# A change to a kernel

A Trainium2 kernel in raw Bass. Each change is traced through the code before it is run; then its result is given, and at the end why.

## The inputs

From the reference program:

~~~python
kernel_name = 'mk_adaln_d2_jaxref_r8_f68f57'
~~~

The reference program's inputs, by name, type and shape:

~~~text
L0_attn_hidden_states: float32 [2, 1024, 128]
L0_attn_Wq: float32 [1024, 128]
L0_attn_Wk: float32 [256, 128]
L0_attn_Wv: float32 [256, 128]
L0_attn_Wo: float32 [128, 1024]
L0_ffn_gate_w: float32 [32, 128]
L0_ffn_w1: float32 [32, 128, 96]
L0_ffn_w3: float32 [32, 128, 96]
L0_ffn_w2: float32 [32, 96, 128]
L0_ffn_e_bias: float32 [32]
L0_c: float32 [2, 128]
L0_wmod: float32 [128, 768]
L1_attn_W_q: float32 [128, 128]
L1_attn_b_q: float32 [128]
L1_attn_W_k: float32 [128, 128]
L1_attn_b_k: float32 [128]
L1_attn_W_v: float32 [128, 128]
L1_attn_b_v: float32 [128]
L1_attn_W_o: float32 [128, 128]
L1_attn_b_o: float32 [128]
L1_ffn_ln1_w: float32 [128]
L1_ffn_ln2_w: float32 [128]
L1_ffn_Wq: float32 [128, 128]
L1_ffn_bq: float32 [128]
L1_ffn_Wk: float32 [128, 32]
L1_ffn_bk: float32 [32]
L1_ffn_Wv: float32 [128, 32]
L1_ffn_bv: float32 [32]
L1_ffn_qn_w: float32 [8]
L1_ffn_kn_w: float32 [8]
L1_ffn_Wg: float32 [8, 8]
L1_ffn_bg: float32 [8]
L1_ffn_Wo: float32 [128, 128]
L1_ffn_bo: float32 [128]
L1_ffn_Wr: float32 [128, 8]
L1_ffn_br: float32 [8]
L1_ffn_W1: float32 [8, 128, 512]
L1_ffn_b1: float32 [8, 512]
L1_ffn_W2: float32 [8, 256, 128]
L1_ffn_b2: float32 [8, 128]
L1_c: float32 [2, 128]
L1_wmod: float32 [128, 768]
~~~

## The kernel

This version passes the check below. Parts that the changes do not touch are left out, as marked.

~~~python
from contextlib import ExitStack
import numpy as np
import concourse.bass as bass
from concourse import mybir
F32 = mybir.dt.float32
F32R = mybir.dt.float32r
BF16 = mybir.dt.bfloat16
U32 = mybir.dt.uint32
ALU = mybir.AluOpType
ACT = mybir.ActivationFunctionType
AX = mybir.AxisListType.X
P = 128
B, S, D = 2, 1024, 128
T = B * S
NT = T // P
NC = T // 512
TPB = S // P
CPB = S // 512
# ... lines 19 to 24 stand in the diff
def column(ap, n, inner):
    return ap.unsqueeze(2).broadcast_to((P, n, inner))
# ... lines 27 to 29 left out
        for ch in range(qt // 4 + 1):
# ... lines 31 to 35 left out
def stage_load(nc, k, a):
    with ExitStack() as c:
        sem = lambda n: c.enter_context(nc.semaphore(n))
        sb = lambda n, s, d=F32: c.enter_context(nc.sbuf_tensor(n, s, d))
        loaded, silu_done, mod_done, chain, masks_ready = (sem("ld_loaded"), sem("ld_silu"), sem("ld_mod"),
                                                           sem("ld_chain"), sem("ld_masks"))
# ... lines 42 to 48 stand in the diff
            (halves[:, :, :], a["halves"]), (cT[:, :, :], a["cT"]), (wmod[:, 0, :], a["wmod"][:, 0, :]), (k.ident[:, :], a["ident"]),
            (masks[:, :, :], a["masks"]), (wmod[:, 1, :], a["wmod"][:, 1, :]),
            (k.x[:, :, :], a["x"].rearrange("b (t p) d -> p (b t) d", p=P)), (k.wv0[:, :], a["wv0"]),
# ... lines 52 to 58 stand in the diff
            (k.wo1[:, :], a["wo1"]), (k.wr[:, :], a["wr"]), (k.b2[:, :], a["b2"]),
        ]
        k.n_params = len(later)
        with nc.Block() as block:
            @block.sync
# ... lines 64 to 69 stand in the diff
            def _(pool):
                nc.gpsimd.memset(k.y[:, :], 0.0)
            @block.scalar
            def _(act):
                act.wait_ge(loaded, 16 * len(first))
                nc.scalar.activation(sig[:, :, :], cT[:, :, :], ACT.Sigmoid).then_inc(silu_done, 1)
            @block.tensor
            def _(pe):
                pe.wait_ge(chain, 2)
                for layer in range(2):
                    for j in range(6):
                        last = nc.tensor.matmul(k.bank(layer)[:, 2 * j:2 * j + 2], wmod[:, layer, j * D:(j + 1) * D],
                                                cT[:, layer, :], start=True, stop=True)
                last.then_inc(mod_done, 1)
            @block.vector
            def _(dve):
                n = [0]
                def link(ins):
                    n[0] += 1
                    ins.then_inc(chain, 1)
                    dve.wait_ge(chain, n[0])
# ... lines 91 to 112 left out
                link(nc.vector.tensor_scalar(big, big, 0.25, None, ALU.max))
                link(nc.vector.tensor_scalar(sign, g, 0.0, 2.0, ALU.is_ge, ALU.mult))
                link(nc.vector.scalar_tensor_tensor(out=g, in0=sign, scalar=-1.0, in1=big,
# ... lines 116 to 122 stand in the diff
    k.ln_used.turns = used.turns + (NC if y is not None else 0)
    k.ln_used.tiles = used.tiles + (NT if tiles else 0)
    st, mv, std, rs, nb = k.ln_st, k.ln_mv, k.ln_std, k.ln_rs, k.ln_nb
    xn = k.tmp0
    sq = k.tmp1_flat
    width = tiles[1] if tiles else 0
    def chunk(ap, ch):
        return ap[:, ch * 512:(ch + 1) * 512]
    def four(ch):
        return slice(4 * ch, 4 * ch + 4)
    with nc.Block() as block:
        if y is None:
            @block.sync
            def _(sp):
                sp.wait_ge(k.params_ld, 16 * k.n_params)
        @block.tensor
        def _(pe):
# ... lines 140 to 146 left out
            def turn_back(ch):
                pe.wait_ge(xn_dve, used.all + ch + 1)
                pe.wait_ge(xn_act, used.all + ch + 1)
# ... lines 150 to 153 left out
            def use(ch):
                w = tiles[0]
                if y is not None and ch == 0:
# ... lines 157 to 169 stand in the diff
                for ch in range(NC):
# ... lines 171 to 178 left out
        def _(dve):
            n = [k.ln_links]
            def link(ins):
                n[0] += 1
                ins.then_inc(chain, 1)
                dve.wait_ge(chain, n[0])
# ... lines 185 to 232 left out
        def _(act):
            def deviation(ch):
                t4 = four(ch)
                act.wait_ge(spread, used.all + ch + 1)
                nc.scalar.activation(std[:, t4], mv[:, t4, 1], ACT.Sqrt, bias=k.eps[:, 0:1]).then_inc(stds, 1)
            def centre(ch):
                act.wait_ge(ready, used.all + ch + 1)
# ... lines 240 to 243 left out
            def out(ch):
                b = ch // CPB
# ... lines 246 to 258 stand in the diff
                    pre(act, ch).then_inc(scaled, 1)
# ... lines 260 to 270 left out
            out(2)
# ... lines 272 to 280 stand in the diff
    hd = 64
# ... lines 282 to 309 left out
    with ExitStack() as c:
        sem = lambda n: c.enter_context(nc.semaphore(name + n))
# ... lines 312 to 315 left out
        q_hi, v_done, m_ready = sem("q_hi"), sem("v_done"), sem("m_ready")
# ... lines 317 to 323 stand in the diff
        m_set = sem("m_set")
# ... lines 325 to 329 left out
        def score_banks(slot):
            first = 2 + 2 * (slot % 2)
# ... lines 332 to 338 left out
        block = c.enter_context(nc.Block())
# ... lines 340 to 562 left out
        def _(sp):
            def load(group):
                kv, par = divmod(group, B)
                if group >= 2:
                    sp.wait_ge(q_hi, NPROJ * (group - 1))
                sp.dma_start(k.wqk[:, par, :], wqk[kv]).then_inc(in_ld[par], 16)
# ... lines 569 to 572 left out
            def rows(group, last):
                row = k.qB[group % 2][hd:hd + 1, :, :].bitcast(F32).rearrange("o h q -> o (h q)")
# ... lines 575 to 584 left out
            def spread(g):
                sp.wait_ge(rec_done, g)
                sp.wait_ge(on_done, REP * g)
# ... lines 588 to 599 stand in the diff
                    spread(g)
                if g + 1 < G:
                    copy_q(g + 1)
                    rows(g + 1, base(g) + NPREP - 1)
                if g:
                    sp.wait_ge(w_free, base(g) + (LAST_FIN + 3 if g + 1 < G else NFIN - 1 + 3))
# ... lines 606 to 612 left out
def stage_attention8(nc, k, name, q_dram, k_dram, o_dram, oT):
    G = NKV * B
    hd = D // NH
    scale = float(hd) ** -0.5
    TERMS = 4 * hd
    CT = P // REP
    UNITS = [(0, kt) for kt in range(4)] + [(1, kt) for kt in range(TPB)]
    NU = len(UNITS)
# ... lines 621 to 659 left out
        last = NU * (G - 1) + 1
# ... lines 661 to 664 left out
    with ExitStack() as c:
        sem = lambda n: c.enter_context(nc.semaphore(name + n))
        s_full, p_done, masked, pv_done = sem("s_full"), sem("p_done"), sem("masked"), sem("pv_done")
        x_full, x_free, folded, turned = sem("x_full"), sem("x_free"), sem("folded"), sem("turned")
        o_copied = sem("o_copied")
        in_ld = [sem("in_ld0"), sem("in_ld1"), sem("in_ld2")]
# ... lines 671 to 676 left out
        Q = [k.qA[0][:, 0:2, :], k.qA[0][:, 2:4, :], k.qA[1][:, 0:2, :]]
# ... lines 678 to 687 left out
        with nc.Block() as block:
# ... lines 689 to 835 left out
            def _(pool):
                nc.gpsimd.memset(k.qA[1][:, :, :].bitcast(F32), 0.0).then_inc(cleared, 1)
                pool.wait_ge(cleared, 1)
                for at in (TERMS, 64 + TERMS):
                    ins = nc.gpsimd.memset(kOne[2][at:at + 1, :].bitcast(F32), 1.0)
                ins.then_inc(cleared, 1)
                for n in range(STEPS):
                    if on_diagonal(n):
                        lo = unit_lo(n)
                        pool.wait_ge(p_done, first_score[n + 1])
                        tile = probs(n)[:, :, lo:lo + P]
                        nc.gpsimd.affine_select(tile, tile, [[0, REP], [1, P]], ALU.is_ge, 0.0, base=0,
                                                channel_multiplier=-1).then_inc(masked, 1)
            @block.sync
            def _(sp):
# ... lines 851 to 909 left out
                sp.wait_ge(o_st, 16 * REP * (G - 1))
                sp.dma_start(oT[:, 0:S], o_dram[:, :, 0:S].rearrange("h d q -> (h d) q")).then_inc(oT_ld, 16)
                gather_sums(G - 1)
                spread(G - 1)
                store(G - 1)
# ... lines 915 to 991 stand in the diff
        ld_up = [sem("ldu0"), sem("ldu1")]
        ld_dn = [sem("ldd0"), sem("ldd1")]
# ... lines 994 to 1000 stand in the diff
        prepared = sem("prepared")
        wUp = sb("wUp", [P, 2, 2 * MT * M])
# ... lines 1003 to 1010 stand in the diff
        wH = [wf[:, par * UP:(par + 1) * UP] for par in range(2)]
        wL = [wf[:, (2 + par) * UP:(3 + par) * UP] for par in range(2)]
        dH = [k.kH[par][0:M, 0:MT * D] for par in range(2)]
        dL = [k.kH[par][0:M, S // 2:S // 2 + MT * D] for par in range(2)]
# ... lines 1015 to 1018 left out
        def acc(ch):
            return k.bank(4 + ch)
# ... lines 1021 to 1028 left out
        with nc.Block() as block:
            @block.sync
            def _(sp):
                def one(x, e):
                    return x[bass.ds(e, 1)].rearrange("o p n -> (o p) n")
# ... lines 1034 to 1036 left out
                def load_down(e, par):
                    sp.dma_start(wD[0:M, par, :], one(wd, e)).then_inc(ld_dn[par], 16)
                def load(e, par):
                    for q in range(parts):
                        sp.dma_start(k.cb[q * M // parts:(q + 1) * M // parts, par, :],
                                     comb_dram[bass.ds(parts * e + q, 1), :].broadcast_to((M // parts, T)))\
                            .then_inc(ld[par], 16)
                    if bias is not None:
                        sp.dma_start(bi[:, par, :], one(bias, e)).then_inc(ld[par], 16)
# ... lines 1046 to 1052 stand in the diff
                        sp.wait_ge(w_low, 2 * (2 * j + par - 1))
                        load_up(2 * j + par, par)
                        load_down(2 * j + par, par)
                        sp.wait_ge(f_full, JOBS * (2 * j + par - 1))
                        load(2 * j + par, par)
            @block.tensor
            def _(pe):
                def up(e, par, i):
# ... lines 1061 to 1066 stand in the diff
                        at = half_ab * MT * M + m * M
                        for r, (w, h) in enumerate(((wH, hH), (wH, hL), (wL, hH))):
                            ins = nc.tensor.matmul(bank[0:M, :], w[par][:, at:at + M], h[:, cols],
                                                   start=(r == 0), stop=(r == 2))
                    ins.then_inc(up_full, 1)
                def down(e, par, i):
                    ch, m = divmod(i, MT)
                    if i == 0:
                        pe.wait_ge(w_low, 2 * e + 2)
# ... lines 1076 to 1078 left out
                    for r, (w, f) in enumerate(((dH, fH), (dH, fL), (dL, fH))):
                        ins = nc.tensor.matmul(acc(ch), w[par][:, m * D:(m + 1) * D], f[0:M, i % 2, :],
# ... lines 1081 to 1093 stand in the diff
                            up(e, par, i + 2)
                        elif not last:
# ... lines 1096 to 1103 left out
            def _(act):
                def split(e, par, half):
                    act.wait_ge(ld_up[par], 32 * (half + 1))
                    nc.scalar.copy(wH[par], wUp[:, par, :]).then_inc(w_high, 1)
                def split_down(e, par, half):
                    act.wait_ge(ld_dn[par], 16 * (half + 1))
                    nc.scalar.copy(dH[par], wD[0:M, par, :]).then_inc(w_high, 1)
                def high(n, i):
# ... lines 1112 to 1129 stand in the diff
                        ga, gb = up_banks(i)
                        if bias is None:
                            ins = nc.scalar.activation(k.gate[0:M, i % 2, :], ga[0:M, :], ACTF)
                        else:
                            ins = nc.scalar.activation(k.gate[0:M, i % 2, :], gb[0:M, :], ACTF,
                                                       bias=bi[0:M, par, MT + m:MT + m + 1])
# ... lines 1136 to 1140 left out
                if b2 is None:
                    for ch in range(NC):
                        act.wait_ge(a_free, 2 + JOBS * (E - 1) + MT * (ch + 1))
                        finish(act, ch, acc(ch))
            @block.gpsimd
# ... lines 1146 to 1160 stand in the diff
                dve.sem_inc(a_free, 2)
                def low(n, i):
# ... lines 1163 to 1175 stand in the diff
                        dve.wait_ge(s_full, n + 1)
                        ga, gb = up_banks(i)
                        gate = k.gate[0:M, i % 2, :]
                        mul = k.gmul[0:M, i % 2, :]
                        if bias is None:
                            nc.vector.tensor_tensor(mul, gb[0:M, :], gate, ALU.mult).then_inc(up_free, 1)
                        else:
                            nc.vector.scalar_tensor_tensor(out=mul, in0=ga[0:M, :], scalar=bi[0:M, par, m:m + 1],
                                                           in1=gate, op0=ALU.add, op1=ALU.mult).then_inc(up_free, 1)
# ... lines 1185 to 1192 stand in the diff
                    dve.wait_ge(prepared, NC)
                    for ch in range(NC):
                        dve.wait_ge(a_free, 2 + JOBS * (E - 1) + MT * (ch + 1))
                        finish(dve, ch, acc(ch))
def stage_linear(nc, k, hT, y):
    with ExitStack() as c:
        sem = lambda n: c.enter_context(nc.semaphore("lin" + n))
        sb = lambda n, s, d=F32: c.enter_context(nc.sbuf_tensor("lin" + n, s, d))
        ones, proj, taken, decayed, kv_full, kv_ready, q_turned, qT_ready = (
            sem(n) for n in ("ones", "proj", "taken", "decayed", "kv_full", "kv_ready", "q_turned", "qT_ready"))
        out_full, den_done, o_copied, rec_done, o_ready, o_turned, oT_ready, y_full = (
            sem(n) for n in ("out_full", "den_done", "o_copied", "rec_done", "o_ready", "o_turned", "oT_ready",
                             "y_full"))
# ... lines 1206 to 1297 left out
def stage_rope(nc, k, qkv, q_dram, k_dram):
    HQK = NH + NKV
    hd = D // NH
    with ExitStack() as c:
        sem = lambda n: c.enter_context(nc.semaphore("rope" + n))
        sb = lambda n, s, d=F32: c.enter_context(nc.sbuf_tensor("rope" + n, s, d))
        chain, rotated, sq_ready, var_ready, std_ready, ready, turned, high, low, stored, padded = (
            sem(n) for n in ("chain", "rotated", "sq", "var", "std", "ready", "turned", "high", "low", "stored", "padded"))
        r = k.rope_out
        sq = k.rope_sq
        ms = sb("ms", [P, 3, NT * HQK])
        tiles = lambda b: slice(b * TPB, (b + 1) * TPB)
# ... lines 1310 to 1316 left out
                def link(ins):
                    n[0] += 1
                    ins.then_inc(chain, 1)
                    dve.wait_ge(chain, n[0])
# ... lines 1321 to 1371 left out
            def _(pe):
                for t in range(NT):
                    if t % TPB == 0:
                        pe.wait_ge(ready, t // TPB + 1)
                    cols = slice((t % 4) * P, (t % 4 + 1) * P)
                    nc.tensor.transpose(k.bank(t // 4)[:, cols], r[:, t, 0:D], k.ident[:, :])
                    ins = nc.tensor.transpose(k.bank(4 + t // 4)[0:32, cols], r[:, t, D:D + 32], k.ident[:, :])
                    if t % 4 == 3:
                        ins.then_inc(turned, 1)
            @block.gpsimd
            def _(pool):
                nc.gpsimd.memset(k.VP[:, :, :, hd:hd + 1], 1.0)
                nc.gpsimd.memset(k.VP[:, :, :, hd + 1:], 0.0).then_inc(padded, 1)
                pool.wait_ge(padded, 1)
                nc.gpsimd.memset(k.qA[0][:, :, :].bitcast(F32), 0.0)
                for stack in (k.kL[0], k.kL[1], k.kH[0], k.kH[1]):
                    ins = nc.gpsimd.memset(stack[:, :].bitcast(F32), 0.0)
                ins.then_inc(padded, 1)
                pool.wait_ge(padded, 2)
                for at in (4 * hd, 64 + 4 * hd):
                    for p in range(2):
                        nc.gpsimd.memset(k.kH[p][at:at + 1, :].bitcast(F32), 1.0)
            @block.sync
            def _(sp):
                for b in range(B):
                    sp.wait_ge(low, 2 * CPB * (b + 1))
                    for part in range(2):
                        cols = slice(part * T + b * S, part * T + (b + 1) * S)
                        for copy in range(2):
                            at = (2 * part + copy) * hd
                            sp.dma_start(k_dram[:, at:at + hd, b * S:(b + 1) * S],
                                         kh[:, cols].bitcast(F32)).then_inc(stored, 16)
                            at = (2 * copy + part) * hd
                            sp.dma_start(q_dram[:, at:at + hd, b * S:(b + 1) * S],
                                         qh[:, cols].bitcast(F32)).then_inc(stored, 16)
                sp.wait_ge(stored, 16 * 8 * B)
def stage_gate(nc, k, hT, oT, h2T, ln, w, bias, logits):
    g = sq = k.tmp1_flat
    E = logits.shape[2]
    with ExitStack() as c:
        sem = lambda n: c.enter_context(nc.semaphore("gate" + n))
        gate_full, gated, prod, out_full, updated = (sem(n) for n in ("full", "gated", "prod", "out", "updated"))
        sums_full, diag_ready, r_full, chain = (sem(n) for n in ("sums", "diag", "rows", "chain"))
        squared, r_std, r_ready = k.ln_sems[13:16]
        def chunk(ap, ch):
            return ap[:, ch * 512:(ch + 1) * 512]
        def by_tile(ch):
            return k.bank(ch)[:, 0:64].rearrange("p (t n) -> p t n", t=4)
        with nc.Block() as block:
# ... lines 1421 to 1455 left out
            def _(act):
                for ch in range(NC):
                    act.wait_ge(gate_full, ch + 1)
                    nc.scalar.activation(chunk(g, ch), k.bank(ch), ACT.Sigmoid, bias=k.col("bg")).then_inc(gated, 1)
                for ch in range(NC):
                    act.wait_ge(updated, ch + 1)
                    nc.scalar.activation(chunk(sq, ch), chunk(hT, ch), ACT.Square).then_inc(squared, 1)
                    act.wait_ge(sums_full, ch + 1)
                    nc.scalar.activation(k.rms_std[:, 4 * ch:4 * ch + 4], by_tile(ch)[:, :, E], ACT.Sqrt,
                                         bias=k.eps[:, 1:2], scale=1.0 / D).then_inc(r_std, 1)
            @block.vector
            def _(dve):
                n = [0]
                def link(ins):
                    n[0] += 1
                    ins.then_inc(chain, 1)
                    dve.wait_ge(chain, n[0])
# ... lines 1473 to 1506 left out
                scale_chunk(2)
# ... lines 1508 to 1514 stand in the diff
            @block.tensor
            def _(pe):
                for t in range(NT):
                    ins = nc.tensor.transpose(k.bank(t // 4)[:, (t % 4) * P:(t % 4 + 1) * P],
                                              y[:, t * P:(t + 1) * P], k.ident[:, :])
                    if t % 4 == 3:
                        ins.then_inc(turned, 1)
            @block.vector
            def _(dve):
                for ch in range(NC):
                    dve.wait_ge(turned, used.turns + ch + 1)
                    t4 = slice(4 * ch, 4 * ch + 4)
                    nc.vector.tensor_tensor(k.x[:, t4, :], k.bank(ch).rearrange("p (t d) -> p t d", t=4),
                                            k.x[:, t4, :], ALU.add).then_inc(added, 1)
            @block.sync
            def _(sp):
                for ch in range(NC):
# ... lines 1532 to 1538 stand in the diff
    k = Core()
    with ExitStack() as c:
        sb = lambda n, s, d=F32: c.enter_context(nc.sbuf_tensor(n, s, d))
        k.ps = c.enter_context(nc.psum_tensor("ps", [P, 8 * 512], F32))
        k.bank = lambda i: k.ps[:, i * 512:(i + 1) * 512]
        k.x = sb("x_res", [P, NT, D])
        k.hT = sb("hT", [P, T])
        k.y = sb("y", [P, T])
        k.cT = k.y
# ... lines 1548 to 1553 left out
        k.rB = sb("rB", [P, REP * S])
# ... lines 1555 to 1562 left out
        k.cb = shared[:, 0:4 * S].rearrange("p (s q) -> p s q", s=2)
        k.gate = PTf[:, 0:S].rearrange("p (s q) -> p s q", s=2)
        k.gmul = PTf[:, S:2 * S].rearrange("p (s q) -> p s q", s=2)
        k.hid = shared[:, 6 * S:7 * S].rearrange("p (s q) -> p s q", s=2)
# ... lines 1567 to 1569 left out
        k.oU_flat = oUf[:, 0:T]
# ... lines 1571 to 1577 left out
        k.wqk = sb("wqk", [P, 2, 3 * P])
# ... lines 1579 to 1584 left out
        k.ident = sb("ident", [P, P])
        k.ident_bf = sb("ident_bf", [P, P], BF16)
        k.masks = sb("masks", [P, 2, P], BF16)
        k.halves = sb("halves", [P, 2, 2, P], BF16)
# ... lines 1589 to 1595 stand in the diff
        k.rows = sb("rows", [P, sum(n for _, n in ROWS)])
        k.one_col = sb("one_col", [P, 1])
        k.ones = sb("ones", [P, P])
# ... lines 1599 to 1606 stand in the diff
        k.lin_wo = sb("lin_wo", [P, D])
# ... lines 1608 to 1611 left out
        k.b2 = sb("b2", [8, D])
        k.logits = sb("logits", [P, NT, 32])
        starts = {}
        at = 0
# ... lines 1616 to 1618 left out
        k.row = lambda nme: k.rows[:, starts[nme][0]:starts[nme][0] + starts[nme][1]]
        k.col = lambda nme: k.cols[:, COLS.index(nme):COLS.index(nme) + 1]
        k.mod_col = lambda layer, j, b: k.mod[:, layer, j, b:b + 1]
        dram = lambda n, s: nc.dram_tensor(n, s, F32, kind="Internal").ap()
        comb0, comb1 = dram("comb0", (96, T)), dram("comb1", (8, T))
        q_dram, k_dram = dram("q_split", (NH, 32, T)), dram("k_split", (NKV, 32, T))
# ... lines 1625 to 1634 stand in the diff
        def store_v(dve, t, bank):
# ... lines 1636 to 1641 left out
        def store_logits(E, bias):
            def store(dve, t, bank):
                o = k.logits[:, t, 0:E]
                if bias is None:
                    return nc.vector.tensor_copy(o, bank)
# ... lines 1647 to 1656 stand in the diff
            return nc.vector.scalar_tensor_tensor(out=ffn_qkv[:, t, :], in0=bank, scalar=k.rms_r[:, t:t + 1],
                                                  in1=k.row("ffn_b"), op0=ALU.mult, op1=ALU.add)
        stage_ln(nc, k, "n3", k.hT, m1(4), m1(3), k.y, None, (k.ffn_w[:, :], 192, store_qkv), rms=k.col("ln1"))
        stage_rope(nc, k, ffn_qkv, q_dram, k_dram)
# ... lines 1661 to 1667 stand in the diff
        def finish1(dve, ch, acc):
# ... lines 1669 to 1675 stand in the diff
    i = np.arange(P)
    hd = D // NH
    masks = np.zeros((P, 2, P), f)
# ... lines 1679 to 1682 left out
    for part in range(2):
        rows = slice(part * 64, (part + 1) * 64)
        halves[:, 0, part, :] = np.tile(np.eye(P, dtype=f)[rows], (2, 1))
        halves[:, 1, part, :] = np.tile(masks[rows, 1, :], (2, 1))
    dec = np.exp(-pos / f(S)).astype(f).reshape(TPB, P).T
    inv = (1.0 / f(10000.0) ** (np.arange(0, hd, 2, dtype=f) / f(hd))).astype(f)
# ... lines 1689 to 1697 stand in the diff
def packed(w):
    return w.transpose(1, 0, 2).reshape(D, 24, P).transpose(1, 0, 2)
def layout(inp):
    g = {n: np.asarray(v) for n, v in inp.items()}
    t = lambda n: g[n].T
    cols = {"lin_bo": g["L1_attn_b_o"], "bg": np.tile(g["L1_ffn_bg"], NH), "ffn_bo": g["L1_ffn_bo"],
            "ln1": g["L1_ffn_ln1_w"], "ln2": g["L1_ffn_ln2_w"],
            "q_w": np.tile(g["L1_ffn_qn_w"], NH), "k_w": np.tile(g["L1_ffn_kn_w"], NH)}
    rows = {"e_bias": g["L0_ffn_e_bias"],
# ... lines 1707 to 1711 left out
    wqk = np.concatenate([wk, wk, wq], axis=2).transpose(1, 0, 2)
# ... lines 1713 to 1745 left out
~~~

## The check

Each version is built for the chip and then run in the instruction-level simulator with its race detector on. The run must end, and the outputs must be finite and agree with the reference within bounds. A version can fail by a data race, a semaphore race, a deadlock, NaN or inf, wrong values, a read of memory that it has not written, or a refusal by the build. The simulator fills memory that was never written with NaN and refuses most reads of bytes that still belong to an earlier tile. The race detector takes semaphore waits and drains, with what follows from them, as order. Queue order serves between TensorE's matmuls and transposes, except in the row-tile case below; on another engine it does not order a compute instruction's write after an earlier compute instruction's read, whatever the distance. It also counts as data races, when nothing orders them, two engines on one PSUM bank and 32-partition quadrant, reads included; two matmuls from different row tiles of one tiling mode into one bank and quadrant; and two Pool instructions in which different Q7 cores both read or both write the same 16 partitions, the cores being counted from each operand's start partition. A wait on an engine's compute instruction covers its earlier compute instructions. Most reads of SBUF or PSUM bytes last written under another tensor's name are refused, padding included.

## Change 1, to the kernel above

~~~diff
--- before.py
+++ after.py
@@ -19,6 +19,8 @@
 NH, NKV = 16, 4
 REP = NH // NKV
 MASKED = -1e30
+ABSENT = -3e38
+CHOSEN = 3e38
 LN_EPS, RMS_EPS = 1e-5, 1e-6
 class Core:
     pass
@@ -42,7 +44,7 @@
         cT = sb("cT", [P, 2, B])
         sig = sb("cT_sig", [P, 2, B])
         wmod = sb("wmod", [P, 2, 6 * D])
-        masks = sb("masks_f32", [P, 2, P])
+        masks = k.rB[:, 4 * P:6 * P].rearrange("p (a n) -> p a n", a=2)
         halves = k.rB[:, 0:4 * P].rearrange("p (a n) -> p a n", a=4)
         tmp = sb("mod_tmp", [P, 3, 8])
         first = [
@@ -52,7 +54,7 @@
         ]
         later = [
             (k.dec[:, :], a["dec"]), (k.rope[:, :, :, :], a["rope"]),
-            (k.iota[:, :], a["iota"]), (k.headmask[:, :], a["headmask"]), (k.headsel[:, :], a["headsel"]),
+            (k.sel[:, :, :], a["sel"]), (k.headmask[:, :], a["headmask"]), (k.headsel[:, :], a["headsel"]),
             (k.cols[:, :], a["cols"]), (k.rows[:, :], a["rows"].broadcast_to((P, k.rows.shape[1]))),
             (k.gate0[:, :], a["gate0"]), (k.lin_w[:, :], a["lin_w"]),
             (k.lin_wo[:, :], a["lin_wo"]), (k.ffn_w[:, :], a["ffn_w"]), (k.wg[:, :], a["wg"]),
@@ -64,6 +66,8 @@
             def _(sp):
                 for dst, src in first:
                     sp.dma_start(dst, src).then_inc(loaded, 16)
+                for group in range(2):
+                    sp.dma_start(k.wqk[:, group, :], a["wqk0"][0]).then_inc(k.a0_in[group], 16)
                 for dst, src in later:
                     sp.dma_start(dst, src).then_inc(k.params_ld, 16)
             @block.gpsimd
@@ -116,7 +120,7 @@
                                                     op0=ALU.add, op1=ALU.mult))
 def stage_ln(nc, k, name, dst, scale, shift, y=None, pre=None, tiles=None, rms=None):
     (chain, scaled, turned, added, spread, stds, ready, xn_dve, xn_act, back, out_full, tile_full, tile_taken,
-     squared, r_std, r_ready) = k.ln_sems
+     squared, r_std, r_ready, summed) = k.ln_sems
     used = k.ln_used
     k.ln_used = Core()
     k.ln_used.all = used.all + NC
@@ -157,13 +161,13 @@
                     pe.wait_ge(added, used.turns + NC)
                 pe.wait_ge(out_full, used.all + ch + 1)
                 if rms:
-                    pe.wait_ge(squared, ch + 1)
+                    for t in range(4 * ch, 4 * ch + 4):
+                        ins = nc.tensor.transpose(k.bank(4 + ch)[:, (t % 4) * P:(t % 4 + 1) * P],
+                                                  dst[:, t * P:(t + 1) * P], k.ident[:, :])
+                    ins.then_inc(squared, 1)
                 for t in range(4 * ch, 4 * ch + 4):
                     if ch:
                         pe.wait_ge(tile_taken, used.tiles + t - 3)
-                    if rms:
-                        nc.tensor.matmul(k.bank(t % 4)[:, width:width + 1], sq[:, t * P:(t + 1) * P],
-                                         k.one_col[:, :], start=True, stop=True)
                     nc.tensor.matmul(k.bank(t % 4)[:, 0:width], dst[:, t * P:(t + 1) * P], w,
                                      start=True, stop=True, skip_group_check=True).then_inc(tile_full, 1)
             if y is not None:
@@ -246,13 +250,14 @@
                 act.wait_ge(back, used.all + ch + 1)
                 nc.scalar.activation(chunk(dst, ch), k.bank(4 + ch), ACT.Identity, bias=shift(b),
                                      scale=scale(b)).then_inc(out_full, 1)
-                if rms:
-                    act.wait_ge(out_full, used.all + ch + 1)
-                    nc.scalar.activation(chunk(sq, ch), chunk(dst, ch), ACT.Square).then_inc(squared, 1)
             def rms_deviation(ch):
-                act.wait_ge(tile_full, used.tiles + 4 * ch + 4)
-                sums = k.ps[:, 0:4 * 512].rearrange("p (t n) -> p t n", t=4)[:, :, width]
-                nc.scalar.activation(k.rms_std[:, four(ch)], sums, ACT.Sqrt, bias=k.eps[:, 1:2],
+                act.wait_ge(squared, ch + 1)
+                for t in range(4 * ch, 4 * ch + 4):
+                    ins = nc.scalar.activation(sq[:, t * P:(t + 1) * P], k.bank(4 + ch)[:, (t % 4) * P:(t % 4 + 1) * P],
+                                               ACT.Square, accum_out=k.rms_sum[:, t:t + 1])
+                ins.then_inc(summed, 1)
+                act.wait_ge(summed, ch + 1)
+                nc.scalar.activation(k.rms_std[:, four(ch)], k.rms_sum[:, four(ch)], ACT.Sqrt, bias=k.eps[:, 1:2],
                                      scale=1.0 / D).then_inc(r_std, 1)
             if pre:
                 for ch in range(NC):
@@ -272,9 +277,10 @@
             if rms:
                 rms_deviation(1)
             centre(3)
+            if rms:
+                rms_deviation(2)
             out(3)
             if rms:
-                rms_deviation(2)
                 rms_deviation(3)
 def stage_attention64(nc, k, name, hT, wqk, wo, y):
     G = NKV * B
@@ -317,7 +323,7 @@
         qb_ld = [sem("qb_ld0"), sem("qb_ld1")]
         masked = sem("masked")
         m_row = [sem("m_row0"), sem("m_row1")]
-        in_ld = [sem("in_ld0"), sem("in_ld1")]
+        in_ld = k.a0_in
         wo_ld, sum_ld, rec_done, rec_st, rec_ld = (sem(n) for n in (
             "wo_ld", "sum_ld", "rec_done", "rec_st", "rec_ld"))
         on_done = sem("on_done")
@@ -588,12 +594,11 @@
                 sp.dma_start(rec_dram.rearrange("o (p j) -> (o p) j", p=P), k.rs[:, :]).then_inc(rec_st, 16)
                 sp.wait_ge(rec_st, 16 * g)
                 sp.dma_start(k.rB[0:hd, :], rec_dram.broadcast_to((hd, REP * S))).then_inc(rec_ld, 16)
-            load(0)
             copy_q(0)
             rows(0, NPREP - 1)
             load_wo(0)
             for g in range(G):
-                if g + 1 < G:
+                if 0 < g < G - 1:
                     load(g + 1)
                 if g:
                     gather_sums(g)
@@ -915,77 +920,7 @@
                 sp.wait_ge(o_st, 16 * REP * G)
                 sp.dma_start(oT[:, S:T], o_dram[:, :, S:T].rearrange("h d q -> (h d) q")).then_inc(oT_ld, 16)
                 sp.wait_ge(oT_ld, 32)
-def stage_combine(nc, k, name, E, logits, comb_dram, gated, e_bias):
-    with ExitStack() as c:
-        sem = lambda n: c.enter_context(nc.semaphore(name + n))
-        sb = lambda n, s, d=F32: c.enter_context(nc.sbuf_tensor(name + n, s, d))
-        chain, scored, weights, turned, copied, stored = (
-            sem(n) for n in ("chain", "scored", "weights", "turned", "copied", "stored"))
-        score = sb("score", [P, NT, E])
-        comb = sb("comb", [P, NT, E])
-        copies = comb_dram.shape[0] // E
-        pick = sb("pick", [P, NT, E])
-        top = sb("top", [P, NT, 8])
-        at = sb("at", [P, NT, 8], U32)
-        atf = sb("atf", [P, NT, 8])
-        tot = sb("tot", [P, 2, NT])
-        K = 4 if gated else 1
-        with nc.Block() as block:
-            if gated:
-                @block.scalar
-                def _(act):
-                    nc.scalar.activation(score[:, :, :], logits[:, :, :], ACT.Sigmoid).then_inc(scored, 1)
-            @block.vector
-            def _(dve):
-                n = [0]
-                def link(ins):
-                    n[0] += 1
-                    ins.then_inc(chain, 1)
-                    dve.wait_ge(chain, n[0])
-                ranked = logits
-                if gated:
-                    dve.wait_ge(scored, 1)
-                    bias = e_bias.unsqueeze(1).broadcast_to((P, NT, E))
-                    link(nc.vector.tensor_tensor(logits[:, :, :], score[:, :, :], bias, ALU.add))
-                for t in range(NT):
-                    ins = nc.vector.max(top[:, t, :], ranked[:, t, :])
-                link(ins)
-                for t in range(NT):
-                    ins = nc.vector.max_index(at[:, t, :], top[:, t, :], ranked[:, t, :])
-                link(ins)
-                link(nc.vector.tensor_copy(atf[:, :, :], at[:, :, :]))
-                iota = k.iota[:, 0:E].unsqueeze(1).broadcast_to((P, NT, E))
-                for r in range(K):
-                    o = comb if r == 0 else pick
-                    link(nc.vector.tensor_tensor(o[:, :, :], iota, atf[:, :, r:r + 1].broadcast_to((P, NT, E)),
-                                                 ALU.is_equal))
-                    if r:
-                        link(nc.vector.tensor_tensor(comb[:, :, :], comb[:, :, :], pick[:, :, :], ALU.add))
-                if gated:
-                    link(nc.vector.tensor_tensor(comb[:, :, :], comb[:, :, :], score[:, :, :], ALU.mult))
-                    link(nc.vector.tensor_reduce(tot[:, 0, :], comb[:, :, :], AX, ALU.add))
-                    link(nc.vector.reciprocal(tot[:, 1, :], tot[:, 0, :]))
-                    link(nc.vector.tensor_tensor(comb[:, :, :], comb[:, :, :], column(tot[:, 1, :], NT, E), ALU.mult))
-                nc.vector.tensor_copy(pick[:, 0, :], comb[:, 0, :]).then_inc(weights, 1)
-                for ch in range(NC):
-                    dve.wait_ge(turned, ch + 1)
-                    nc.vector.tensor_copy(k.cT[0:E, ch * 512:(ch + 1) * 512], k.bank(ch)[0:E, :]).then_inc(copied, 1)
-            @block.tensor
-            def _(pe):
-                pe.wait_ge(weights, 1)
-                for t in range(NT):
-                    ins = nc.tensor.transpose(k.bank(t // 4)[0:E, (t % 4) * P:(t % 4 + 1) * P], comb[:, t, :],
-                                              k.ident[:, :])
-                    if t % 4 == 3:
-                        ins.then_inc(turned, 1)
-            @block.sync
-            def _(sp):
-                sp.wait_ge(copied, NC)
-                rows = comb_dram.rearrange("(e r) t -> e r t", r=copies)
-                for r in range(copies):
-                    sp.dma_start(rows[:, r, :], k.cT[0:E, :]).then_inc(stored, 16)
-                sp.wait_ge(stored, 16 * copies)
-def stage_experts(nc, k, name, E, M, MT, hT, wa, wb, wd, bias, comb_dram, b2, finish, prepare=None):
+def stage_experts(nc, k, name, E, M, MT, hT, wa, wb, wd, bias, comb_dram, b2, finish, choose, prepare=None):
     with ExitStack() as c:
         sem = lambda n: c.enter_context(nc.semaphore(name + n))
         sb = lambda n, s, d=F32: c.enter_context(nc.sbuf_tensor(name + n, s, d))
@@ -994,7 +929,6 @@
         ld = [sem("ld0"), sem("ld1")]
         h_high, h_low = sem("h_high"), sem("h_low")
         w_high, w_low = sem("w_high"), sem("w_low")
-        passed = sem("passed")
         f_full, f_high = sem("f_full"), sem("f_high")
         up_full, up_free = sem("up_full"), sem("up_free")
         s_full, a_full, a_free = sem("s_full"), sem("a_full"), sem("a_free")
@@ -1003,8 +937,15 @@
         wD = sb("wD", [P, 2, MT * D])
         bi = sb("bias", [P, 2, 2 * MT])
         JOBS = NC * MT
-        parts = comb_dram.shape[0] // E
+        parts = 4 if choose.gated else 1
         NLD = 16 * (parts + (bias is not None))
+        CE, logits = choose.E, choose.logits
+        scored, weights, turned, copied, stored, rows_full, rows_taken, links = (
+            sem(n) for n in ("scored", "weights", "turned", "copied", "stored", "rows_full", "rows_taken", "links"))
+        score, comb = (k.oU_flat[:, i * NT * CE:(i + 1) * NT * CE].rearrange("p (t e) -> p t e", t=NT)
+                       for i in range(2))
+        top = sb("top", [P, NT, 8])
+        tot = sb("tot", [P, 2, NT])
         UP = 2 * MT * M
         hH, hL = (k.qA[0][:, 2 * i:2 * i + 2, :].rearrange("p s q -> p (s q)") for i in range(2))
         wf = k.qA[1][:, :, :].rearrange("p s q -> p (s q)")
@@ -1046,7 +987,14 @@
                 for e in range(2):
                     load_up(e, e)
                     load_down(e, e)
-                load(0, 0)
+                if bias is not None:
+                    sp.dma_start(bi[:, 0, :], one(bias, 0)).then_inc(ld[0], 16)
+                sp.wait_ge(copied, NC)
+                copies = comb_dram.shape[0] // CE
+                rows = comb_dram.rearrange("(e r) t -> e r t", r=copies)
+                for r in range(copies):
+                    sp.dma_start(rows[:, r, :], k.cT[0:CE, :]).then_inc(stored, 16)
+                sp.wait_ge(stored, 16 * copies)
                 load(1, 1)
                 with sp.Fori(1, E // 2) as j:
                     for par in range(2):
@@ -1061,6 +1009,8 @@
                     ch, m = divmod(i, MT)
                     if i == 0:
                         pe.wait_ge(w_low, 2 * e + 1)
+                    if isinstance(e, int) and e == 0 and m == 0:
+                        pe.wait_ge(h_low, ch + 1)
                     pe.wait_ge(up_free, JOBS * e + i + 1)
                     cols = slice(ch * 512, (ch + 1) * 512)
                     for half_ab, bank in enumerate(up_banks(i)):
@@ -1081,13 +1031,24 @@
                                                start=(opens and r == 0), stop=(closing and r == 2),
                                                skip_group_check=True)
                     ins.then_inc(a_free, 1)
+                up(0, 0, 0)
+                pe.wait_ge(weights, 1)
+                for t in range(NT):
+                    ins = nc.tensor.transpose(acc(t // 4)[0:CE, (t % 4) * P:(t % 4 + 1) * P], comb[:, t, :],
+                                              k.ident[:, :])
+                    if t % 4 == 3:
+                        ins.then_inc(turned, 1)
+                for ch in range(NC):
+                    if ch == 1:
+                        up(0, 0, 1)
+                    pe.wait_ge(copied, ch + 1)
+                    nc.tensor.matmul(acc(ch), k.sel[0:CE, choose.sel, :], k.cT[0:CE, ch * 512:(ch + 1) * 512],
+                                     start=True, stop=True, skip_group_check=True).then_inc(rows_full, 1)
                 if b2 is not None:
                     for ch in range(NC):
+                        pe.wait_ge(rows_taken, ch + 1)
                         nc.tensor.matmul(acc(ch), b2[:, :], k.cT[0:E, ch * 512:(ch + 1) * 512],
                                          start=True, stop=False, skip_group_check=True)
-                pe.wait_ge(h_low, NC)
-                up(0, 0, 0)
-                up(0, 0, 1)
                 def expert(e, par, half, first=False, last=False):
                     for i in range(JOBS):
                         if i + 2 < JOBS:
@@ -1112,18 +1073,25 @@
                     act.wait_ge(f_full, n + 1)
                     act.wait_ge(a_free, n + 1)
                     nc.scalar.copy(fH[0:M, i % 2, :], k.hid[0:M, i % 2, :]).then_inc(f_high, 1)
-                split(0, 0, 0)
-                split_down(0, 0, 0)
                 for ch in range(NC):
                     cols = slice(ch * 512, (ch + 1) * 512)
                     nc.scalar.copy(hH[:, cols], hT[:, cols]).then_inc(h_high, 1)
+                    if ch == 0 and choose.gated:
+                        nc.scalar.activation(score[:, :, :], logits[:, :, :], ACT.Sigmoid).then_inc(scored, 1)
+                    if ch == 0:
+                        split(0, 0, 0)
+                        split_down(0, 0, 0)
+                if MT > 1:
+                    for ch in range(NC):
+                        act.wait_ge(rows_full, ch + 1)
+                        nc.scalar.copy(k.cb[:, 0, ch * 512:(ch + 1) * 512], acc(ch)).then_inc(rows_taken, 1)
                 def expert(e, par, half, first=False, last=False):
                     if bias is not None:
-                        act.wait_ge(ld[par], NLD * (half + 1))
+                        act.wait_ge(ld[par], NLD * (half + 1) if par else NLD * half + 16)
                     for i in range(JOBS):
                         m = i % MT
                         act.wait_ge(up_full, JOBS * e + i + 1)
-                        if i == 1 and not last:
+                        if i == 0 and not last:
                             split(e + 1, 1 - par, half + par)
                         if i == 3 and not last:
                             split_down(e + 1, 1 - par, half + par)
@@ -1146,15 +1114,12 @@
             def _(pool):
                 def low(n, out, whole, high):
                     pool.wait_ge(w_high, n + 1)
-                    pool.sem_inc(passed, 1)
                     nc.gpsimd.tensor_tensor(out, whole, high.bitcast(F32), ALU.subtract).then_inc(w_low, 1)
+                low(0, wL[0], wUp[:, 0, :], wH[0])
+                low(1, dL[0], wD[0:M, 0, :], dH[0])
                 if b2 is not None:
                     for ch in range(NC):
                         prepare(pool, ch).then_inc(prepared, 1)
-                with pool.Fori(0, E // 2) as j:
-                    for par in range(2):
-                        low(4 * j + 2 * par, wL[par], wUp[:, par, :], wH[par])
-                        low(4 * j + 2 * par + 1, dL[par], wD[0:M, par, :], dH[par])
             @block.vector
             def _(dve):
                 dve.sem_inc(up_free, 2)
@@ -1163,13 +1128,51 @@
                     dve.wait_ge(f_high, n + 1)
                     nc.vector.tensor_tensor(fL[0:M, i % 2, :], k.hid[0:M, i % 2, :], fH[0:M, i % 2, :].bitcast(F32),
                                             ALU.subtract).then_inc(a_full, 1)
-                for ch in range(NC):
+                def low_part(ch):
                     cols = slice(ch * 512, (ch + 1) * 512)
                     dve.wait_ge(h_high, ch + 1)
                     nc.vector.tensor_tensor(hL[:, cols], hT[:, cols], hH[:, cols].bitcast(F32), ALU.subtract)\
                         .then_inc(h_low, 1)
+                n_links = [0]
+                def link(ins):
+                    n_links[0] += 1
+                    ins.then_inc(links, 1)
+                    dve.wait_ge(links, n_links[0])
+                def low_weights(n, out, whole, high):
+                    dve.wait_ge(w_high, n + 1)
+                    nc.vector.tensor_tensor(out, whole, high.bitcast(F32), ALU.subtract).then_inc(w_low, 1)
+                low_part(0)
+                if choose.gated:
+                    dve.wait_ge(scored, 1)
+                    link(nc.vector.tensor_tensor(logits[:, :, :], score[:, :, :],
+                                                 choose.e_bias.unsqueeze(1).broadcast_to((P, NT, CE)), ALU.add))
+                for t in range(NT):
+                    ins = nc.vector.max(top[:, t, :], logits[:, t, :])
+                link(ins)
+                link(nc.vector.memset(top[:, :, choose.K:8], ABSENT))
+                for t in range(NT):
+                    ins = nc.vector.match_replace(comb[:, t, :], top[:, t, :], logits[:, t, :], CHOSEN)
+                link(ins)
+                if choose.gated:
+                    link(nc.vector.scalar_tensor_tensor(out=comb[:, :, :], in0=comb[:, :, :], scalar=CHOSEN,
+                                                        in1=score[:, :, :], op0=ALU.is_equal, op1=ALU.mult))
+                    link(nc.vector.tensor_reduce(tot[:, 0, :], comb[:, :, :], AX, ALU.add))
+                    link(nc.vector.reciprocal(tot[:, 1, :], tot[:, 0, :]))
+                    nc.vector.tensor_tensor(comb[:, :, :], comb[:, :, :], column(tot[:, 1, :], NT, CE), ALU.mult)\
+                        .then_inc(weights, 1)
+                else:
+                    nc.vector.tensor_scalar(comb[:, :, :], comb[:, :, :], CHOSEN, None, ALU.is_equal)\
+                        .then_inc(weights, 1)
+                for ch in range(NC):
+                    if ch + 1 < NC:
+                        low_part(ch + 1)
+                    dve.wait_ge(turned, ch + 1)
+                    nc.vector.tensor_copy(k.cT[0:CE, ch * 512:(ch + 1) * 512], acc(ch)[0:CE, :]).then_inc(copied, 1)
                 def expert(e, par, half, first=False, last=False):
-                    dve.wait_ge(ld[par], NLD * (half + 1))
+                    if not first:
+                        dve.wait_ge(ld[par], NLD * (half + 1) if par else NLD * half + 16 * (bias is not None))
+                    elif bias is not None:
+                        dve.wait_ge(ld[0], 16)
                     for i in range(JOBS):
                         ch, m = divmod(i, MT)
                         n = JOBS * e + i
@@ -1185,8 +1188,17 @@
                         if i or not first:
                             low(n - 1, i + 1)
                         dve.wait_ge(up_free, n + 3)
-                        nc.vector.tensor_tensor(k.hid[0:M, i % 2, :], mul, k.cb[0:M, par, ch * 512:(ch + 1) * 512],
-                                                ALU.mult).then_inc(f_full, 1)
+                        rows = k.cb[0:M, par, ch * 512:(ch + 1) * 512]
+                        if first and MT == 1:
+                            dve.wait_ge(rows_full, ch + 1)
+                            rows = acc(ch)
+                        elif first and m == 0:
+                            dve.wait_ge(rows_taken, ch + 1)
+                        nc.vector.tensor_tensor(k.hid[0:M, i % 2, :], mul, rows, ALU.mult).then_inc(f_full, 1)
+                        if i == 0 and not last:
+                            low_weights(2 * e + 2, wL[1 - par], wUp[:, 1 - par, :], wH[1 - par])
+                        if i == 3 and not last:
+                            low_weights(2 * e + 3, dL[1 - par], wD[0:M, 1 - par, :], dH[1 - par])
                 pairs(dve, expert)
                 low(JOBS * E - 1, 1)
                 if b2 is not None:
@@ -1508,7 +1520,7 @@
                 scale_chunk(3)
 def stage_finish(nc, k, y, out):
     with ExitStack() as c:
-        stored = c.enter_context(nc.semaphore("fin_stored"))
+        stored = k.params_ld
         turned, added, used = k.ln_sems[2], k.ln_sems[3], k.ln_used
         rows = out.rearrange("b (t p) d -> p (b t) d", p=P)
         with nc.Block() as block:
@@ -1532,7 +1544,7 @@
                     t4 = slice(4 * ch, 4 * ch + 4)
                     sp.wait_ge(added, used.turns + ch + 1)
                     sp.dma_start(rows[:, t4, :], k.x[:, t4, :]).then_inc(stored, 16)
-                sp.wait_ge(stored, 16 * NC)
+                sp.wait_ge(stored, 16 * (k.n_params + NC))
 COLS = ["lin_bo", "bg", "ffn_bo", "ln1", "ln2", "q_w", "k_w"]
 ROWS = [("e_bias", 32), ("lin_b", 3 * D), ("ffn_b", 192), ("br", 8)]
 def program(nc, a, out):
@@ -1589,7 +1601,7 @@
         k.mod = sb("mod", [P, 2, 6, B])
         k.dec = sb("dec", [P, TPB])
         k.rope = sb("rope", [P, 2, TPB, 4])
-        k.iota = sb("iota", [P, 32])
+        k.sel = sb("sel", [32, 2, P])
         k.headmask = sb("headmask", [P, D])
         k.headsel = sb("headsel", [P, NH])
         k.cols = sb("cols", [P, len(COLS)])
@@ -1599,8 +1611,8 @@
         k.eps = sb("eps", [P, 2])
         k.ln_st = sb("ln_st", [P, NT, 6])
         k.ln_mv = sb("ln_mv", [P, NT, 2])
-        k.ln_std, k.ln_rs, k.ln_nb, k.rms_std, k.rms_r = (
-            sb(n, [P, NT]) for n in ("ln_std", "ln_rs", "ln_nb", "rms_std", "rms_r"))
+        k.ln_std, k.ln_rs, k.ln_nb, k.rms_std, k.rms_r, k.rms_sum = (
+            sb(n, [P, NT]) for n in ("ln_std", "ln_rs", "ln_nb", "rms_std", "rms_r", "rms_sum"))
         k.wv0 = sb("wv0", [P, 256])
         k.gate0 = sb("gate0", [P, 32])
         k.lin_w = sb("lin_w", [P, 3 * D])
@@ -1625,10 +1637,11 @@
         o_dram = dram("o_heads", (NH, 8, T))
         k.ln_sems = [c.enter_context(nc.semaphore("ln_" + n)) for n in (
             "chain", "scaled", "turned", "added", "spread", "stds", "ready", "xn_dve", "xn_act", "back", "out",
-            "tile_full", "tile_taken", "squared", "r_std", "r_ready")]
+            "tile_full", "tile_taken", "squared", "r_std", "r_ready", "summed")]
         k.ln_used = Core()
         k.ln_used.all = k.ln_used.turns = k.ln_used.tiles = k.ln_links = 0
         k.params_ld = c.enter_context(nc.semaphore("params_ld"))
+        k.a0_in = [c.enter_context(nc.semaphore("a0in_ld" + n)) for n in "01"]
         stage_load(nc, k, a)
         m0 = lambda j: (lambda b: k.mod_col(0, j, b))
         m1 = lambda j: (lambda b: k.mod_col(1, j, b))
@@ -1647,10 +1660,14 @@
                 return nc.vector.tensor_tensor(o, bank, bias, ALU.add)
             return store
         stage_ln(nc, k, "n1", k.hT, m0(4), m0(3), k.y, scale_y, (k.gate0[:, :], 32, store_logits(32, None)))
-        stage_combine(nc, k, "c0", 32, k.logits, comb0, True, k.row("e_bias"))
+        choose0, choose1 = Core(), Core()
+        choose0.E, choose0.K, choose0.gated, choose0.sel = 32, 4, True, 0
+        choose0.logits, choose0.e_bias = k.logits, k.row("e_bias")
+        choose1.E, choose1.K, choose1.gated, choose1.sel = 8, 1, False, 1
+        choose1.logits = k.logits[:, :, 0:8]
         def finish0(act, ch, acc):
             nc.scalar.activation(k.y[:, ch * 512:(ch + 1) * 512], acc, ACT.Identity, scale=k.mod_col(0, 5, ch // CPB))
-        stage_experts(nc, k, "e0", 24, P, 1, k.hT, a["w1"], a["w3"], a["w2"], None, comb0, None, finish0)
+        stage_experts(nc, k, "e0", 24, P, 1, k.hT, a["w1"], a["w3"], a["w2"], None, comb0, None, finish0, choose0)
         stage_ln(nc, k, "n2", k.hT, m1(1), m1(0), k.y)
         stage_linear(nc, k, k.hT, k.y)
         def store_qkv(dve, t, bank):
@@ -1661,7 +1678,6 @@
         stage_attention8(nc, k, "a1", q_dram, k_dram, o_dram, k.tmp0_flat)
         h2T = k.rB_flat
         stage_gate(nc, k, k.hT, k.tmp0_flat, h2T, k.col("ln2"), k.wr[:, :], k.row("br"), k.logits[:, :, 0:8])
-        stage_combine(nc, k, "c1", 8, k.logits[:, :, 0:8], comb1, False, None)
         def prepare1(pool, ch):
             hc = k.hT[:, ch * 512:(ch + 1) * 512]
             return nc.gpsimd.tensor_scalar(hc, hc, k.mod_col(1, 5, ch // CPB), None, ALU.mult)
@@ -1669,7 +1685,7 @@
             cols = slice(ch * 512, (ch + 1) * 512)
             nc.vector.scalar_tensor_tensor(out=k.y[:, cols], in0=acc, scalar=k.mod_col(1, 5, ch // CPB),
                                            in1=k.hT[:, cols], op0=ALU.mult, op1=ALU.add)
-        stage_experts(nc, k, "e1", 8, P, 2, h2T, a["W1a"], a["W1b"], a["W2"], a["b1"], comb1, k.b2, finish1, prepare1)
+        stage_experts(nc, k, "e1", 8, P, 2, h2T, a["W1a"], a["W1b"], a["W2"], a["b1"], comb1, k.b2, finish1, choose1, prepare1)
         stage_finish(nc, k, k.y, out)
 def constants():
     f = np.float32
@@ -1689,9 +1705,12 @@
     ang = (pos[:, None] * inv[None, :]).astype(f)
     rope = np.stack([np.cos(ang), np.sin(ang)]).astype(f).reshape(2, TPB, P, hd // 2).transpose(2, 0, 1, 3)
     head = i // hd
+    sel = np.zeros((32, 2, P), f)
+    sel[i // 96, 0, i] = 1.0
+    sel[0, 1, :] = 1.0
     return {
         "ident": np.eye(P, dtype=f), "masks": masks, "halves": halves.reshape(P, 4, P), "dec": dec, "rope": rope,
-        "iota": np.tile(np.arange(32, dtype=f), (P, 1)),
+        "sel": sel,
         "headmask": (head[:, None] == head[None, :]).astype(f),
         "headsel": (head[:, None] == np.arange(NH)[None, :]).astype(f),
     }
~~~

### Trace

1. The hunks, in diff order.
- Constants ABSENT and CHOSEN are added.
- `masks` moves into `k.rB[:, 512:768]`, `k.sel` replaces `k.iota`, and two wqk loads go onto `k.a0_in`.
- stage_ln: the sum of squares becomes PE transposes into bank 4+ch plus ACT Square with `accum_out`. `squared` is now incremented by PE, and `summed` is new.
- stage_attention64: `in_ld = k.a0_in`, `load(0)` is dropped, and loads run only for 0 < g < G-1.
- stage_combine is removed. Its routing moves into stage_experts: `score` and `comb` in `k.oU_flat`, `top`, `tot`, and new semaphores.
- sync: the first row load becomes bias only, followed by the cT store.
- PE: `up(0,0,0)` comes early, then transposes into banks 4..7, then selection matmuls.
- ACT: reordered, with row copies for MT>1.
- Pool: only `low(0)` and `low(1)` stay. DVE takes the other weight lows, on the same `w_low`.
- stage_finish uses `params_ld`. `rms_sum`, `sel`, `a0_in` and the choose objects are created.

2. Load stage. `masks` columns 512..767 of rB do not meet `halves` at 0..511, and both are views of one tensor. Their DMAs are in `first`, whose 16*len(first) is awaited.

3. wqk. Groups 0 and 1 both have kv=0, for par 0 and 1, and `a["wqk0"][0]` fills both slots, one increment of 16 each. Later loads are g+1 = 2..7 for g = 1..6, so each group is loaded once. Group 2 still waits `q_hi` before its write.

4. RMS path in stage_ln. Can PE overwrite bank 4+ch while ACT still reads it in `out(ch)`? PE waits `out_full >= used.all+ch+1`, and that increment is on the ACT instruction reading the bank. ACT then waits `squared >= ch+1` and reads the transposes. A token's features lie along the free axis after the transpose, so `accum_out` gives the per-token sum. `summed` orders the four sums before Sqrt. `rms_deviation(2)` now precedes `out(3)`: it needs use(2)'s transposes, hence use(0)'s tiles taken, hence r_std for chunk 0, issued earlier by ACT. No visible cycle; the exact PE order is in left-out lines.

5. stage_gate takes `ln_sems[13:16]`, still squared, r_std, r_ready, with the same counts (NC each), because `summed` is appended at index 16.

6. Row selection. comb0 has 96 rows and CE=32, so copies=3. Block 0 has four 32-row parts, routed to 0,0,0,1, which is i//96. comb1 has copies=1 and `sel[0,1,:]=1`. The matmul contracts over CE partitions, and the 512-column output is one bank.

7. Routing values. `match_replace` marks the K top values with 3e38 and the others of `top` are ABSENT. Each step is linked on `links`. Gated: (comb==CHOSEN)*score, then normalised. `score` and `comb` use 512 columns each of the 2048 in `oU_flat`.

8. Banks 4..7. PE transposes, DVE copies to cT (`copied`), and PE waits `copied >= ch+1` before the selection write. For MT=1 DVE reads acc(ch) after `rows_full`. The down matmul then overwrites acc(ch); it consumes fL, which DVE makes after that read in DVE order, though the wait on it is in left-out lines. For MT=2 ACT copies to cb, and the b2 matmul waits `rows_taken`. These banks are apart from the up banks, as far as the printed lines show.

9. ld counts. Without bias, ld[0] starts at 0, and e=2 has half=1 and waits NLD. With bias, e=0 waits 16 and e=2 waits NLD+16. ld[1] keeps NLD*(half+1). `load(1,1)` follows `stored`, so comb_dram is landed.

10. Reuse of weight buffers by DVE. `low_weights(2e+2)` at i=0 writes wL[1-par]. It waits w_high, which ACT gives after up_full of (e,0), and PE has by then finished all ups of e-1. At i=3 dL[1-par] is written after up_full of (e,3). up(e,3) already follows down(e-1,last) in PE order. Those writes are covered against PE's reads.

11. `w_low` itself. Before, only Pool incremented it. Now Pool gives two increments: `low(0, wL[0], ...)` after w_high>=1 and `low(1, dL[0], ...)` after w_high>=2. DVE gives the rest, first from `low_weights(2*e+2, ...)` at e=0, i=0. PE waits `w_low >= 1` in up(0,0,0) and `w_low >= 2` in down(0,0,0), the latter meaning that dL[0] is ready. Can DVE's increment come before Pool's second?

12. Follow DVE backwards. Its first low_weights needs w_high>=3. ACT gives this in `split(1, 1, 0)` at i=0, after `up_full >= 1` and ld_up[1]. up_full 1 comes from up(0,0,0), which waits w_low>=1, h_low>=1 and up_free. None of these contains Pool's second subtraction. ACT's split_down(0) precedes it, but that only enables Pool and does not show that Pool finished.

13. The other waits of DVE before that point are `scored`, `links`, `turned`, `h_high`, `s_full`, `up_free` and `rows_full`. They are fed by ACT, by DVE itself, or by PE. PE up to the selection matmuls waits `w_low >= 1`, `weights`, `copied`, `h_low` and `up_free`. The left-out up_full consumer before s_full is ACT's activation, also without a Pool wait. `prepared` is awaited only at the end of e1.

14. Could PE's wait in down(0,0,0) precede DVE's increment and so order it? DVE increments right after its f_full and does not wait for down. Low(0), which gives a_full, comes at i=1, later in DVE order. So w_low can go 1 (Pool), 2 (DVE), with dL[0] unfinished, and PE's `w_low >= 2` passes. The wait can be met by DVE's increment, which is not ordered with Pool's second. In practice Pool likely finishes early, since much routing work lies between, but no edge says so. The Trainium skill's DMA page describes the same arithmetic for transfers sharing one semaphore: another's increments fill the count.

15. Later waits: w_low>=3 for e=1 needs all three increments, so it holds. The ambiguity is confined to the value 2, in both expert stages. The Fori waits of sync start beyond it.

16. stage_finish. params_ld was awaited at 16*n_params in the first stage_ln. The stores then bring it to 16*(n_params+4), the value awaited.

17. Weighing. Arithmetic, banks and row loads close. The open place is `w_low`, shared by Pool and DVE with no order between Pool's second and DVE's first increment, while PE waits for 2. The accompanying dL[0] read would be a data race only on the unlucky schedule; the semaphore ambiguity exists on every one. The forecast is a semaphore race in the first expert stage, with some chance that the observed order hides it.

Verdict before the run: it fails with a semaphore race (chance of passing: 24 in 100).

### Result

The version failed with a data race.

~~~text
RaceCondition: Single-core race (core 0)
READ(kH0) without proper synchronization with prior op WRITE(kH0) which is Pool instruction #275, but this READ is only synchronized with Pool instructions through #274.
Prior Instruction I-5397 :  PL TensorTensor wait:S[e0w_high]>=2 out=[dt.float32r@kH0_set+512:[[1024, 128], [1, 128]]] in=[dt.float32@e0wD_set:[[256, 128], [1, 128]], dt.float32@kH0_set:[[1024, 128], [1, 128]]] op=AluOpType.subtract  update:S[e0w_low]++1
Current Instruction I-4888 :  PE Matmult out=[dt.float32@ps_set+2048:[[4096, 128], [1, 512]]] in=[dt.float32r@qA1_set+2048:[[4096, 128], [1, 512]], dt.float32r@kH0_set+512:[[1024, 128], [1, 128]]] start_tensor_calc=False stop_tensor_calc=False tile_size=(128, 128) tile_position=(0, 0)  update:S[e0a_free]++1
~~~

## Trying a fix

Steps 11 to 14 found this: PE's `w_low >= 2` admits the I-4888 read of `kH0` although only Pool #274 is ordered, not #275, I-5397. `low_weights` must wait for every lower `w_low` count before it increments; that also keeps Pool's work and serves both expert stages.

~~~diff
--- before.py
+++ after.py
@@ -1140,4 +1140,5 @@
                     dve.wait_ge(links, n_links[0])
                 def low_weights(n, out, whole, high):
+                    dve.wait_ge(w_low, n)
                     dve.wait_ge(w_high, n + 1)
                     nc.vector.tensor_tensor(out, whole, high.bitcast(F32), ALU.subtract).then_inc(w_low, 1)
~~~

DVE's first call has n = 2, so its increment now follows both of Pool's, and PE's `w_low >= 2` can only count those. Later calls wait for counts DVE gave itself. Pool's two subtractions need only `w_high`, which ACT gives before its first `up_full` wait, so no cycle appears. The remaining risk is a second fault in the routing, row copies or second expert stage that this race hid. Chance of passing: 80 in 100.

The patched version passed the check.

The run shows that `dve.wait_ge(w_low, n)` in `low_weights` is enough for both expert stages to pass the check; the patched version was not run on a chip. The patch cures the fault. It gives up only DVE's freedom to add before Pool's second subtraction ends. The later waits, on counts that DVE itself completes, add little order.

## Why change 1 failed

A wait proves only what every way of reaching its count implies; the rule follows from the code and the message. In the passing kernel Pool alone incremented `w_low`, so the awaited value meant that both of Pool's subtractions had completed.

A chip's engines are likewise independent and synchronise only by semaphores, so on an unlucky schedule PE could read from `dL[0]` what the buffer held before Pool's subtraction: harm possible, not run.

The trace in hindsight. Steps 11 to 14 reached the cause. Step 17 went wrong on the label. It said "a data race only on the unlucky schedule; the semaphore ambiguity exists on every one", and the verdict forecast a semaphore race. That assumed that the detector needs the bad timing to report the data. The check takes waits "with what follows from them" as order, so the missing edge from `low(1, dL[0], ...)` to the PE read is a data race whatever the timing.

Step 15 says that the wait for 3 needs all three increments. That is false before the repair. DVE's `low_weights(2 * e + 3, ...)` at i=3 does not wait on Pool either, and PE's own wait for 2 can be met by DVE's first increment, so 3 could be one from Pool and two from DVE. The ambiguity is thus not confined to the value 2. The wait for 3 still protects `wL[1]`, because 3 cannot be reached without DVE's first increment.

Step 15's last sentence, that the Fori waits of sync start beyond the value 2, is false too. At j = 1 and par = 0, `sp.wait_ge(w_low, 2 * (2 * j + par - 1))` waits for exactly 2. It guards `wD[0:M, 0, :]`, which Pool's second subtraction reads, against `load_down(2 * j + par, par)`. Before the repair one increment from Pool and one from DVE could let that load overwrite the buffer while Pool still had to read it. Step 17 names only PE's wait for 2 and misses this one.

Step 13's list of DVE waits also leaves out `rows_taken` and `ld[0]` in the second expert stage; ACT and sync feed them, so its conclusion about Pool stands. The patched version closes both gaps of step 15 as well, since DVE adds nothing before `w_low` is 2.

To carry over. When part of a semaphore's increments moves to a second engine, check for every waited count whether the new engine can supply it before the old one finishes. If it can, follow the wait to the data it guards: a read or write that is left unordered there is itself a data race.
